# Edge-gather schedule unrolled at build time, with gather indices taken straight from the source table instead of a staged copy

A Trainium2 kernel in raw Bass, reviewed for correctness before it was run.

## The reference

~~~python
import numpy as np
import jax
import jax.numpy as jnp
def _softmax(x, axis=-1):
    return jax.nn.softmax(x, axis=axis)
def _gelu(x):
    return jax.nn.gelu(x, approximate=True)
def _silu(x):
    return jax.nn.silu(x)
def _sigmoid(x):
    return jax.nn.sigmoid(x)
def _layernorm(x, axis=-1, eps=1e-05):
    m = jnp.mean(x, axis=axis, keepdims=True)
    v = jnp.var(x, axis=axis, keepdims=True)
    return (x - m) / jnp.sqrt(v + eps)
def _scatter_add(tgt, idx, src, axis=0):
    return tgt.at[idx].add(src)
def _segment_sum(src, seg, n):
    return jax.ops.segment_sum(src, seg, n)
kernel_name = 'mk_gps_d1_gnn_r32_3e2af1'
def setup_inputs(seed: int=0):
    np.random.seed(seed)
    _w = jnp.asarray
    def _rec_inputs():
        import jax
        import jax.numpy as jnp
        _gk = jax.random.key(seed)
        x = -8.776e-05 + 1 * jax.random.normal(jax.random.fold_in(_gk, 1), (3125, 256), jnp.float32)
        src = jax.random.randint(jax.random.fold_in(_gk, 2), (50000,), 0, 3125, jnp.int32)
        dst = jnp.minimum((3125 * jax.random.uniform(jax.random.fold_in(_gk, 3), (50000,)) ** 2.0).astype(jnp.int32), 99999)
        _o = jnp.argsort(dst, stable=True)
        src = src[_o]
        dst = dst[_o]
        edge_type_8 = jax.random.randint(jax.random.fold_in(_gk, 12), (50000,), 0, 8, jnp.int32)
        return (x, src, dst, edge_type_8)
    x, src, dst, edge_type_8 = _rec_inputs()
    def _L0_gnn_setup():
        import jax, jax.numpy as jnp
        import numpy as np
        N_NODES = 625
        N_EDGES = 20000
        D = 256
        N_RELS = 8
        N_BASES = 4
        LN_EPS = 1e-05
        key = jax.random.key(seed)
        ks = jax.random.split(key, 8)
        node_feats = jax.random.normal(ks[0], (N_NODES, D), dtype=jnp.float32)
        src = jax.random.randint(ks[1], (N_EDGES,), 0, N_NODES, dtype=jnp.int32)
        dst = jax.random.randint(ks[2], (N_EDGES,), 0, N_NODES, dtype=jnp.int32)
        edge_types = jax.random.randint(ks[3], (N_EDGES,), 0, N_RELS, dtype=jnp.int32)
        basis = jax.random.normal(ks[4], (N_BASES, D, D), dtype=jnp.float32) * (1.0 / np.sqrt(D))
        comp = jax.random.normal(ks[5], (N_RELS, N_BASES), dtype=jnp.float32) * (1.0 / np.sqrt(N_BASES))
        loop_w = jax.random.normal(ks[6], (D, D), dtype=jnp.float32) * (1.0 / np.sqrt(D))
        h_bias = jnp.zeros((D,), dtype=jnp.float32)
        ln_gamma = jnp.ones((D,), dtype=jnp.float32)
        ln_beta = jnp.zeros((D,), dtype=jnp.float32)
        return {'node_feats': node_feats, 'src': src, 'dst': dst, 'edge_types': edge_types, 'basis': basis, 'comp': comp, 'loop_w': loop_w, 'h_bias': h_bias, 'ln_gamma': ln_gamma, 'ln_beta': ln_beta}
    _L0_gnn_all = _L0_gnn_setup()
    _L0_gnn_in = {k: v for k, v in _L0_gnn_all.items() if k in ('basis', 'comp', 'loop_w', 'h_bias', 'ln_gamma', 'ln_beta')}
    del _L0_gnn_all
    def _L0_mix_setup():
        import jax, jax.numpy as jnp
        import numpy as np
        BN_EPS = 1e-05
        key = jax.random.key(seed)
        ks = jax.random.split(key, 4)
        B, N, D = (8, 256, 256)
        outD = 256
        s = 1.0 / np.sqrt(D)
        return {'feature': jax.random.normal(ks[0], (B, N, D), dtype=jnp.float32), 'W_qk': jax.random.normal(ks[1], (2, D, D), dtype=jnp.float32) * s, 'b_qk': jnp.zeros((2, D), dtype=jnp.float32), 'W_v': jax.random.normal(ks[2], (D, outD), dtype=jnp.float32) * s, 'b_v': jnp.zeros((outD,), dtype=jnp.float32), 'gamma': jnp.ones((D,), dtype=jnp.float32), 'beta': jnp.zeros((D,), dtype=jnp.float32)}
    _L0_mix_all = _L0_mix_setup()
    _L0_mix_in = {k: v for k, v in _L0_mix_all.items() if k in ('W_qk', 'b_qk', 'W_v', 'b_v', 'gamma', 'beta')}
    del _L0_mix_all
    def _L0_ffn_setup():
        import jax, jax.numpy as jnp
        import numpy as np
        B, K, D = (512, 16, 256)
        E = 32
        H = int(D * 0.25)
        key = jax.random.key(seed)
        ks = jax.random.split(key, 7)
        d_rs = D ** (-0.5)
        h_rs = H ** (-0.5)
        x = jax.random.normal(ks[0], (B, K, D), dtype=jnp.float32)
        router_w = jax.random.uniform(ks[1], (E, D), jnp.float32, -d_rs, d_rs)
        router_b = jax.random.uniform(ks[2], (E,), jnp.float32, -d_rs, d_rs)
        W1 = jax.random.uniform(ks[3], (E, D, H), jnp.float32, -h_rs, h_rs)
        b1 = jax.random.uniform(ks[4], (E, H), jnp.float32, -h_rs, h_rs)
        W2 = jax.random.uniform(ks[5], (E, H, D), jnp.float32, -d_rs, d_rs)
        b2 = jax.random.uniform(ks[6], (E, D), jnp.float32, -d_rs, d_rs)
        return {'x': x, 'router_w': router_w, 'router_b': router_b, 'W1': W1, 'b1': b1, 'W2': W2, 'b2': b2}
    _L0_ffn_all = _L0_ffn_setup()
    _L0_ffn_in = {k: v for k, v in _L0_ffn_all.items() if k in ('router_w', 'router_b', 'W1', 'b1', 'W2', 'b2')}
    del _L0_ffn_all
    return {'x': x, 'src': src, 'dst': dst, 'edge_type_8': edge_type_8, 'L0_gnn_basis': _L0_gnn_in['basis'], 'L0_gnn_comp': _L0_gnn_in['comp'], 'L0_gnn_loop_w': _L0_gnn_in['loop_w'], 'L0_gnn_h_bias': _L0_gnn_in['h_bias'], 'L0_gnn_ln_gamma': _L0_gnn_in['ln_gamma'], 'L0_gnn_ln_beta': _L0_gnn_in['ln_beta'], 'L0_mix_W_qk': _L0_mix_in['W_qk'], 'L0_mix_b_qk': _L0_mix_in['b_qk'], 'L0_mix_W_v': _L0_mix_in['W_v'], 'L0_mix_b_v': _L0_mix_in['b_v'], 'L0_mix_gamma': _L0_mix_in['gamma'], 'L0_mix_beta': _L0_mix_in['beta'], 'L0_ffn_router_w': _L0_ffn_in['router_w'], 'L0_ffn_router_b': _L0_ffn_in['router_b'], 'L0_ffn_W1': _L0_ffn_in['W1'], 'L0_ffn_b1': _L0_ffn_in['b1'], 'L0_ffn_W2': _L0_ffn_in['W2'], 'L0_ffn_b2': _L0_ffn_in['b2']}
def reference(x, src, dst, edge_type_8, L0_gnn_basis, L0_gnn_comp, L0_gnn_loop_w, L0_gnn_h_bias, L0_gnn_ln_gamma, L0_gnn_ln_beta, L0_mix_W_qk, L0_mix_b_qk, L0_mix_W_v, L0_mix_b_v, L0_mix_gamma, L0_mix_beta, L0_ffn_router_w, L0_ffn_router_b, L0_ffn_W1, L0_ffn_b1, L0_ffn_W2, L0_ffn_b2):
    import jax
    import jax.numpy as jnp
    def _L0_gnn_ref(node_feats, src, dst, edge_types, basis, comp, loop_w, h_bias, ln_gamma, ln_beta):
        import jax, jax.numpy as jnp
        import numpy as np
        N_NODES = 625
        N_EDGES = 20000
        D = 256
        N_RELS = 8
        N_BASES = 4
        LN_EPS = 1e-05
        W = jnp.einsum('rb,bio->rio', comp, basis)
        h_all = jnp.einsum('ni,rio->nro', node_feats, W)
        msgs = h_all[src, edge_types]
        agg = jax.ops.segment_sum(msgs, dst, num_segments=node_feats.shape[0])
        rgcn_out = agg + node_feats @ loop_w + h_bias
        h = jax.nn.gelu(rgcn_out + node_feats, approximate=False)
        mu = jnp.mean(h, axis=-1, keepdims=True)
        var = jnp.mean(jnp.square(h - mu), axis=-1, keepdims=True)
        return (h - mu) * jax.lax.rsqrt(var + LN_EPS) * ln_gamma + ln_beta
    def _L0_mix_ref(feature, W_qk, b_qk, W_v, b_v, gamma, beta):
        import jax, jax.numpy as jnp
        import numpy as np
        BN_EPS = 1e-05
        QK = jnp.einsum('bnd,kde->bkne', feature, W_qk) + b_qk[None, :, None, :]
        value = jnp.einsum('bnd,de->bne', feature, W_v) + b_v
        query = QK[:, 0]
        key = QK[:, 1]
        sm = jax.nn.softmax(key, axis=1)
        lam = jnp.einsum('bnd,bne->bde', sm, value)
        mean = jnp.mean(lam, axis=(0, 2), keepdims=True)
        var = jnp.var(lam, axis=(0, 2), keepdims=True)
        bn = (lam - mean) * jax.lax.rsqrt(var + BN_EPS)
        bn = bn * gamma[None, :, None] + beta[None, :, None]
        return jnp.einsum('bnd,bde->bne', query, bn)
    def _L0_ffn_ref(x, router_w, router_b, W1, b1, W2, b2):
        import jax, jax.numpy as jnp
        import numpy as np
        B, K, D = (512, 16, 256)
        E = 32
        H = int(D * 0.25)
        xf = x.reshape(-1, D)
        logits = xf @ router_w.T + router_b
        idx = jnp.argmax(logits, axis=-1)
        w1t = jnp.take(W1, idx, axis=0)
        h = jnp.einsum('nd,ndh->nh', xf, w1t) + jnp.take(b1, idx, axis=0)
        h = jax.nn.relu(h)
        w2t = jnp.take(W2, idx, axis=0)
        out = jnp.einsum('nh,nhd->nd', h, w2t) + jnp.take(b2, idx, axis=0)
        out = jax.nn.relu(out)
        return out.reshape(x.shape)
    xn = _layernorm(x, axis=-1)
    x = x + _L0_gnn_ref(xn, src, dst, edge_type_8, L0_gnn_basis, L0_gnn_comp, L0_gnn_loop_w, L0_gnn_h_bias, L0_gnn_ln_gamma, L0_gnn_ln_beta) + _L0_mix_ref(xn[None], L0_mix_W_qk, L0_mix_b_qk, L0_mix_W_v, L0_mix_b_v, L0_mix_gamma, L0_mix_beta)[0]
    x = x + _L0_ffn_ref(_layernorm(x, axis=-1)[None], L0_ffn_router_w, L0_ffn_router_b, L0_ffn_W1, L0_ffn_b1, L0_ffn_W2, L0_ffn_b2)[0]
    return x
_drawn_inputs = setup_inputs
def setup_inputs(seed=0):
    import zlib
    import numpy as np
    out = dict(_drawn_inputs(seed))
    spreads = {'L0_gnn_h_bias': (0.0, 0.8),
     'L0_gnn_ln_gamma': (1.0, 0.6),
     'L0_gnn_ln_beta': (0.0, 0.8),
     'L0_mix_b_qk': (0.0, 0.1),
     'L0_mix_b_v': (0.0, 0.1),
     'L0_mix_gamma': (1.0, 0.2),
     'L0_mix_beta': (0.0, 0.1)}
    factors = {'L0_gnn_loop_w': 3.042,
     'L0_ffn_router_w': 6.974,
     'L0_ffn_router_b': 8.0,
     'L0_ffn_W1': 8.0,
     'L0_ffn_b1': 8.0,
     'L0_ffn_W2': 6.644,
     'L0_ffn_b2': 43.756}
    for name, (base, spread) in spreads.items():
        noise = np.random.default_rng([zlib.crc32(name.encode()), seed]).standard_normal(out[name].shape)
        drawn = base * np.exp(spread * noise) if base else spread * noise
        out[name] = jnp.asarray(drawn.astype(out[name].dtype))
    for name, factor in factors.items():
        out[name] = (out[name] * factor).astype(out[name].dtype)
    return out
~~~

## The kernel before

This version passed the check below.

Parts that the change does not touch are left out, as marked.

~~~python
from contextlib import ExitStack
import concourse.bass as bass
from concourse import mybir
from concourse.bass import ds
P = 128
N, D, E = 3125, 256, 50000
R, B, X, H = 8, 4, 32, 64
KD = D // P
NT = -(-N // P)
LAST = N - (NT - 1) * P
NPAD = NT * P
WIN = 36
PAIR = 2
OCT = 8
NOCT = -(-E // (P * OCT))
ETAB = (NOCT + 1) * OCT
ROWG = 4
WROW = ROWG // PAIR
NWIN = ETAB // PAIR
TG = P // R
TC = ETAB // TG
CB = 512 // (TG * B)
PAIRS = (NT - 1) // 2
MAXO = PAIRS // 2
NZ = NOCT - (MAXO + 2 * PAIRS + 6)
LATE = NT - NZ
SLOT_TILES = X + (N - X) // P
GROUPS, GT = 5, NT // 5
GA = 3
EPS = 1e-5
FT = 4
FG = 2
ROW = 2 * D + 1
POS_PARTS = (slice(0, 5), slice(5, NT))
ROUND = float(1 << 23)
NOWHERE = 1 << 20
assert OCT == 4 * PAIR and ETAB % ROWG == 0 and NT % GROUPS == 0 and PAIRS % 2 == 0 and 2 * LATE <= NT
assert SLOT_TILES % (FG * FT) == 0 and SLOT_TILES // FG <= 2 * NZ + 2
ALU = mybir.AluOpType
ACT = mybir.ActivationFunctionType
AX = mybir.AxisListType
# ... lines 42 to 56 left out
def gps_layer(nc, x, src_t, type_rows, dst_t, dst_rows, basis, comp, loop_w, h_bias, ln_gamma, ln_beta,
              w_qk, b_qk, w_v, b_v, bn_gamma, bn_beta, router_w, router_b, w1, b1_t, w2, b2, relation_of,
              group_mask, out):
    with ExitStack() as ctx:
        def sb(name, shape, dt=F32):
            return ctx.enter_context(nc.sbuf_tensor(name, shape, dt))
        def sem(name):
            return ctx.enter_context(nc.semaphore(name))
        xn_d = nc.dram_tensor("xn_d", [N, D], F32).ap()
        bounds_d = nc.dram_tensor("bounds_d", [2, NWIN], I32).ap()
        early_d = nc.dram_tensor("early_d", [NT, P, 2 * D], F32).ap()
        slots_d = nc.dram_tensor("slots_d", [SLOT_TILES * P, ROW], F32).ap()
# ... lines 69 to 71 left out
        xn_raw = both[:, 0:NT * (D + 1)]
        xn = xn_raw.rearrange("p (t f) -> p t f", f=D + 1)
        xnt = both[:, NT * (D + 1):NT * ROW].rearrange("p (k n) -> p k n", n=NPAD)
        token = both[:, :].rearrange("p (t f) -> p t f", f=ROW)
        x2n, x2 = token[:, :, 0:D], token[:, :, D:2 * D]
        gath = sb("gath", [P, OCT, D])
        wmat = sb("wmat", [P, OCT, B, WIN])
        hit = sb("hit", [P, OCT // 2, WIN])
        rel = sb("rel", [P, ETAB])
        wts = sb("wts", [P, B, ETAB])
        src_i = sb("src_i", [P, ETAB], I32)
        dst_i = sb("dst_i", [P, ETAB], I32)
        idx_st = sb("idx_st", [P, OCT], I32)
        base_row = sb("base_row", [1, NWIN], I32)
        comp_rep = sb("comp_rep", [P, B])
        comp_diag = sb("comp_diag", [P, TG, B])
        comp3 = sb("comp3", [P, 3, TG * B], BF16)
        rel_of = sb("rel_of", [P, 1])
        gath_flat = gath[:, :, :].rearrange("p a f -> p (a f)")
        base_bc = gath_flat[:, OCT * D - NWIN:OCT * D].bitcast(I32)
        type_g = acc_raw[:, 0:TC * P].bitcast(I32)
        type_hot = gath_flat[:, 0:TC * P // 2].bitcast(BF16)
        dstr_i = gath_flat[:, 3 * ETAB:3 * ETAB + ROWG * P].bitcast(I32)
        wk_et = sb("wk_et", [P, 2 * KD * D])
        wk = wk_et[:, 0:KD * D].rearrange("p (k f) -> p k f", k=KD)
# ... lines 97 to 107 left out
        ones_row = sb("ones_row", [1, P])
        iota_i = wmat[:, 0, :, :].rearrange("p b w -> p (b w)")[:, 0:P].bitcast(I32)
        iota = sb("iota", [P, P])
        empty = sb("empty", [P, ROW])
# ... lines 112 to 142 left out
        ps = [ctx.enter_context(nc.psum_tensor(f"ps{i}", [P, 512], F32)) for i in range(8)]
# ... lines 144 to 165 left out
        turned = sem("turned")
        xnt_ready = sem("xnt_ready")
        types_loaded = sem("types_loaded")
        hot_ready = sem("hot_ready")
        wts_mult = sem("wts_mult")
        wts_ready = sem("wts_ready")
        v_own = Tally(sem("v_own"))
        p_own = Tally(sem("p_own"))
        empty_made = sem("empty_made")
        numbered = sem("numbered")
        slots_cleared = sem("slots_cleared")
        rwt_turned = sem("rwt_turned")
        rwt_ready = sem("rwt_ready")
        loopw_ready = sem("loopw_ready")
        gathered = [sem(f"gathered{k}") for k in range(OCT)]
        slots_taken = sem("slots_taken")
        idx_staged = sem("idx_staged")
        multiplied = sem("multiplied")
        hit_built = sem("hit_built")
        wmat_built = sem("wmat_built")
        added = sem("added")
        acc_zeroed = sem("acc_zeroed")
        flag_ready = sem("flag_ready")
        max_mult = sem("max_mult")
        max_done = sem("max_done")
        shift_cols = sem("shift_cols")
        shift_turned = sem("shift_turned")
        shift_ready = sem("shift_ready")
        st_copied = sem("st_copied")
# ... lines 195 to 260 left out
        EI = len(early_in)
# ... lines 262 to 287 left out
        ex_f = rel[:, 6 * X:6 * X + SLOT_TILES]
        pos_i = sb("pos_i", [P, NT], I32)
        ex_i = sb("ex_i", [P, SLOT_TILES + FT], I32)
        at = 0
        w1_sb = acc_raw[:, at:at + X * KD * H].rearrange("p (e k h) -> p e k h", k=KD, h=H)
        at += X * KD * H
        w2_sb = acc_raw[0:H + 1, at:at + X * D]
        at += X * D
        b1_sb = acc_raw[0:H, at:at + X]
        at += X
        f_x = acc_raw[:, at:at + FG * FT * ROW].rearrange("p (s f) -> p s f", f=ROW)
        at += FG * FT * ROW
        f_ys = acc_raw[:, at:at + FG * FT * D].rearrange("p (s f) -> p s f", f=D)
        f_xts = gath[:, FT:2 * FT, :]
        f_id = gath_flat[:, 0:FG * FT].bitcast(I32)
        w1_flat = w1_sb.rearrange("p e k h -> p (e k h)")
        f_w = wm_flat[:, 0:FT * KD * H].rearrange("p (s h) -> p s h", s=FT)
        f_hts = wm_flat[0:H + 1, FT * KD * H:FT * KD * H + FT * P].rearrange("p (s n) -> p s n", n=P)
        block = ctx.enter_context(nc.Block())
        def edge_schedule(eng, octet):
            with eng.Fori(0, MAXO) as i:
                octet(i, "max", i)
            q = MAXO
            octet(q, "max_last", None)
            octet(q + 1, "sum_first", None)
            q += 2
            with eng.Fori(0, PAIRS - 1) as i:
                octet(i + q, "sum", i)
            q += PAIRS - 1
            octet(q, "sum_last", PAIRS - 1)
            octet(q + 1, "small_a", None)
            octet(q + 2, "small_b", None)
            octet(q + 3, "small_c", None)
            q += 4
            with eng.Fori(0, PAIRS) as i:
                octet(i + q, "early", i)
            q += PAIRS
            octet(q, "early_last", None)
            q += 1
            with eng.Fori(0, NZ) as i:
                octet(i + q, "product", i)
            assert q + NZ == NOCT
        def row_values(eng, row, greatest):
            return nc.values_load_multi_w_load_instructions(row, engines=(eng.engine,), min_val=0, max_val=greatest)[1]
        @block.sync
        def _(sp):
            sp.dma_start(dstr_i[0:ETAB // ROWG, :], dst_rows.rearrange("(r g) e -> r (g e)", g=ROWG)).then_inc(rows_loaded, 16)
            for g in range(GROUPS):
                full = GT if g < GROUPS - 1 else GT - 1
                a = g * GT * P
                if g == GROUPS - 1:
                    sp.wait_ge(pad_zeroed, 1)
# ... lines 340 to 378 left out
            def early_tiles(i, last=False):
                for j in range(2):
# ... lines 381 to 384 left out
                    if not last:
                        sp.dma_start(xin[:, j, :], x[ds(2 * P * i + P * (j + 2), P), :]).then_inc(xin_loaded[j], 16)
                    elif j == 0:
                        sp.dma_start(xin[0:LAST, 0, :], x[(NT - 1) * P:N, :]).then_inc(xin_loaded[0], 16)
# ... lines 389 to 403 left out
            sp.wait_ge(empty_made, 2)
            sp.wait_ge(early_stored[0], 16 * (PAIRS + 1))
            sp.wait_ge(early_stored[1], 16 * PAIRS)
            sp.wait_ge(early_mult, NT + 1)
            for t in range(NT):
                if t == 4:
                    with sp.Fori(0, SLOT_TILES // FG) as i:
                        sp.wait_ge(z_part, i + 1)
                        sp.dma_start(slots_d[ds(i * FG * P, FG * P), :].rearrange("(a p) f -> p a f", p=P),
                                     empty[:, :].unsqueeze(1).to_broadcast([P, FG, ROW])).then_inc(slots_cleared, 16)
                    sp.wait_ge(multiplied, OCT * (NOCT + 1))
                if t >= EI:
                    sp.wait_ge(x2_done, t - EI + 1)
# ... lines 417 to 425 left out
            with sp.Fori(0, SLOT_TILES // (FG * FT) - 1) as i:
                for s in range(FG * FT):
                    sp.wait_ge(f_y, FG * FT * i + s + FT + 1)
                    sp.dma_start(f_x[:, s, :], slots_d[ds((FG * FT * i + FG * FT + s) * P, P), :]).then_inc(f_in[s], 16)
            for s in range(FG * FT):
                sp.wait_ge(f_stored[s], 16 * SLOT_TILES // (FG * FT))
        @block.gpsimd
        def _(pool):
# ... lines 434 to 440 left out
            g.memset(empty[:, 0:2 * D], 0.0).then_inc(empty_made, 1)
            g.memset(empty[:, 2 * D:ROW].bitcast(I32), NOWHERE).then_inc(empty_made, 1)
            at = p_own.mark(g.iota(iota_i[:, :], pattern=[[1, P]], base=0, channel_multiplier=0))
            g.iota(reach[:, :], pattern=[[P, NZ], [0, OCT // PAIR]], base=P, channel_multiplier=0).then_inc(consts_made, 1)
            pool.wait_ge(p_own.sem, at)
            g.affine_select(out=ident[:, :], in_=ident[:, :], compare_op=ALU.not_equal, fill=1.0, base=0,
                            pattern=[[-1, P]], channel_multiplier=1).then_inc(consts_made, 1)
            g.affine_select(out=identb[:, :], in_=identb[:, :], compare_op=ALU.not_equal, fill=1.0, base=0,
                            pattern=[[-1, P]], channel_multiplier=1).then_inc(consts_made, 1)
            g.affine_select(out=before[:, :], in_=before[:, :], compare_op=ALU.is_gt, fill=0.0, base=0,
                            pattern=[[1, P]], channel_multiplier=-1).then_inc(consts_made, 1)
            g.tensor_copy(iota[:, :], iota_i[:, :]).then_inc(consts_made, 1)
            g.memset(acc_raw[:, TC * P:], 0.0).then_inc(acc_zeroed, 1)
            pool.wait_ge(xn_stored, 16 * (GROUPS + 1))
            pool.wait_ge(rel_ready, 1)
            def octet(q, beside, i):
                for k in range(OCT):
                    if k % (OCT // 2) == 0:
                        pool.wait_ge(idx_staged, 2 * q + 2 * k // OCT + 1)
                    pool.wait_ge(multiplied, OCT * q + k + 1)
                    pool.sem_inc(slots_taken, 1)
                    g.indirect_dma_start(gath[:, k, :], None, xn_d,
                                         bass.IndirectOffsetOnAxis(ap=idx_st[:, k:k + 1], axis=0)).then_inc(gathered[k], 16)
            edge_schedule(pool, octet)
            pool.wait_ge(flag_ready, 2)
            far = pool.value_load(flag[0:1, 0:1], min_val=0, max_val=1)
            with pool.If(far > 0):
                pool.wait_ge(multiplied, OCT * (NOCT + 1))
                pool.wait_ge(idx_staged, 2 * (NOCT + 1))
                with pool.Fori(0, NOCT * OCT) as t:
                    pool.wait_ge(slow_step, (2 * NT + 2) * t + 1)
                    g.tensor_copy(idx_st[:, 0:1], src_i[:, ds(t, 1)]).then_inc(slow_idx, 1)
                    pool.wait_ge(slow_idx, t + 1)
                    pool.sem_inc(slots_taken, 1)
                    g.indirect_dma_start(gath[:, 0, :], None, xn_d,
                                         bass.IndirectOffsetOnAxis(ap=idx_st[:, 0:1], axis=0)).then_inc(slow_gath, 16)
                    pool.wait_ge(slow_gath, 16 * t + 16)
            pool.wait_ge(c_copied, NT)
            g.iota(token[:, :, 2 * D:ROW].bitcast(I32), pattern=[[P, NT], [0, 1]], base=0, channel_multiplier=1).then_inc(numbered, 1)
            for t in range(1, NT + 4):
                pool.wait_ge(var_ab, within(t) + within(t - 3))
# ... lines 482 to 503 left out
            with pool.Fori(0, SLOT_TILES // (FG * FT)) as i:
                for s in range(FG * FT):
                    pool.wait_ge(f_numbers, FG * FT * i + s + 1)
                    pool.wait_ge(f_y, FG * FT * i + s + FT + 1)
                    pool.sem_inc(slots_taken, 1)
                    g.indirect_dma_start(out, bass.IndirectOffsetOnAxis(ap=f_id[:, s:s + 1], axis=0),
                                         f_ys[:, s, :], None, bounds_check=N - 1, oob_is_err=False).then_inc(f_stored[s], 16)
        @block.scalar
        def _(act):
# ... lines 513 to 516 left out
            act.dma_start(type_g, type_rows.rearrange("(g a c) e -> g a (c e)", g=TG, a=1).to_broadcast([TG, R, TC * P])).then_inc(types_loaded, 16)
            act.dma_start(dst_i[:, :], dst_t).then_inc(tables_loaded, 16)
            act.dma_start(src_i[:, :], src_t).then_inc(tables_loaded, 16)
            act.wait_ge(eps_made, 1)
            def xnt_out(w):
                n = 2 * P if w < PAIRS else P
                act.wait_ge(turned, w + 1)
                s.copy(xnt[:, :, 2 * P * w:2 * P * w + n],
                       ps_mix[w % 2][:, :].rearrange("p (k n) -> p k n", k=KD)[:, :, 0:n]).then_inc(xnt_ready, 1)
            for g in range(GROUPS):
                act.wait_ge(var_ready, g + 1)
                s.activation(rstd[:, g * GT:(g + 1) * GT], mv[:, g * GT:(g + 1) * GT, 1], ACT.Sqrt, bias=eps_col[:, :]).then_inc(std_ready, 1)
                act.wait_ge(rstd_ready, g + 1)
                for t in range(g * GT, g * GT + GA):
                    s.activation(xn[:, t, 0:D], xn[:, t, 0:D], ACT.Identity, bias=nmr[:, t:t + 1], scale=rstd[:, t:t + 1]).then_inc(ln_act, 1)
                if g == 1:
                    for w in pairs_within(g - 1):
                        xnt_out(w)
                if g == 2:
                    act.wait_ge(tables_loaded, 32)
                    s.copy(idx_st[:, :], src_i[:, 0:OCT]).then_inc(idx_staged, 2)
            for n, c in enumerate(range(0, TC, CB)):
                w = min(CB, TC - c)
                act.wait_ge(wts_mult, n + 1)
                s.copy(wts[:, :, :].rearrange("p b (g c) -> p c g b", g=TG)[:, c:c + w, :, :],
                       ps_edge[n][:, 0:w * TG * B].rearrange("p (c g b) -> p c g b", c=w, b=B)).then_inc(wts_ready, 1)
            for g in range(1, GROUPS):
                for w in pairs_within(g):
                    xnt_out(w)
            act.wait_ge(rwt_turned, 1)
            s.copy(rwt[:, :, :], ps_sum[0][:, 0:KD * X].rearrange("p (k e) -> p k e", k=KD)).then_inc(rwt_ready, 1)
            def stage_idx(q, half):
                w = OCT // 2
                for k in range(half * w, half * w + w):
                    act.wait_ge(gathered[k], 16 * q + 16)
                s.copy(idx_st[:, half * w:half * w + w], src_i[:, ds(OCT * q + OCT + half * w, w)]).then_inc(idx_staged, 1)
            def octet(q, beside, i):
                if beside in ("sum", "sum_last"):
                    act.wait_ge(keyed, 2 * i + 1)
                    for j in range(2):
                        s.copy(xst[:, j, :, :], xnt[:, :, ds(2 * P * i + P * j, P)]).then_inc(st_copied, 1)
                if beside == "sum_first":
                    s.copy(xst[:, 0, :, :], xnt[:, :, (NT - 1) * P:NT * P]).then_inc(st_copied, 1)
                if beside == "early":
                    act.wait_ge(early_mult, 2 * i + 1)
                    for j in range(2):
                        s.copy(xst[:, j, :, :], xnt[:, :, ds(2 * P * i + P * j, P)]).then_inc(c_copied, 1)
                if beside == "early_last":
                    act.wait_ge(early_mult, 2 * PAIRS + 1)
                    s.copy(xst[:, 0, :, :], xnt[:, :, (NT - 1) * P:NT * P]).then_inc(c_copied, 1)
                if beside == "product":
                    act.wait_ge(added, KD * (OCT // PAIR * q + 4))
                    act.wait_ge(z_part, 2 * i + 1)
                    s.copy(zst[0], acc[:, 0:B, ds(P * i, P)]).then_inc(z_staged, 1)
                    act.wait_ge(z_part, 2 * i + 2)
                    s.copy(zst[1], acc[:, B:2 * B, ds(P * i, P)]).then_inc(z_staged, 1)
                def first(j):
                    if beside in ("sum", "sum_last"):
                        act.wait_ge(summed, 2 * i + 1)
                        act.wait_ge(keyed, 2 * i + j + 2)
                        s.activation(et[:, j, :], ps_mix[j][:, 0:D], ACT.Exp).then_inc(exped, 1)
                    if beside == "early":
                        act.wait_ge(early_mult, 2 * i + j + 2)
                        act.wait_ge(eout_free, 2 * i + j + 1)
                        s.copy(eout[:, j, 0:D], ps_mix[j][:, 0:D]).then_inc(pre_out, 1)
                stage_idx(q, 0)
                if beside == "small_b":
                    act.wait_ge(var_ready, GROUPS + 1)
                    s.activation(rstd[:, 0:KD], mv[:, 0:KD, 1], ACT.Sqrt, bias=eps_col[:, :]).then_inc(std_ready, 1)
                first(0)
                if beside == "sum_first":
                    act.wait_ge(keyed, 1)
                    s.activation(et[0:LAST, 0, :], ps_mix[0][0:LAST, 0:D], ACT.Exp).then_inc(exped, 1)
                if beside == "early_last":
                    act.wait_ge(early_mult, NT + 1)
                    act.wait_ge(eout_free, NT)
                    s.copy(eout[0:LAST, 0, 0:D], ps_mix[0][0:LAST, 0:D]).then_inc(pre_out, 1)
                if beside in ("sum", "sum_last", "early"):
                    stage_idx(q, 1)
                    first(1)
                if beside == "small_c":
                    act.wait_ge(m_mult, 1)
                    s.copy(cmat[:, :, D:2 * D], ps_mix[0][:, :].rearrange("p (k f) -> p k f", k=KD)).then_inc(m_copied, 1)
                if beside not in ("sum", "sum_last", "early"):
                    stage_idx(q, 1)
                if beside == "product":
                    act.wait_ge(z_part, 2 * i + 4)
                    s.copy(x2n[:, ds(i, 1), :], ps_mix[0][:, 0:D].rearrange("p (a f) -> p a f", a=1)).then_inc(z_out, 1)
                if beside == "small_a":
                    act.wait_ge(s_turned, 2)
                    s.copy(tnt, ps_mix[0][:, :].rearrange("p (k d) -> p k d", k=KD)).then_inc(s_copied, 1)
                    s.copy(wqt, ps_mix[1][:, :].rearrange("p (m i) -> p m i", m=KD)).then_inc(s_copied, 1)
            act.sem_inc(pre_out, 2)
            act.sem_inc(z_out, 1)
            edge_schedule(act, octet)
            act.wait_ge(z_out, NZ + 1)
            act.wait_ge(flag_ready, 2)
            redo = act.value_load(flag[0:1, 1:2], min_val=0, max_val=1)
            with act.If(redo > 0):
                for t in range(NZ):
                    act.wait_ge(z_redone, t + 1)
                    s.copy(x2n[:, t, :], ps[t % 2][:, 0:D]).then_inc(z_out, 1)
                act.wait_ge(z_out, 2 * NZ + 1)
            act.sem_inc(z_ready, 1)
            for t in range(NT + 9):
                a = t - 6
                if 0 <= a < NT:
                    act.wait_ge(t_turned, a + 1)
                    if a >= 2:
                        act.wait_ge(logits_mult, a - 1)
                    s.copy(x2nt[:, a % 2, :, 0:rows(a)],
                           ps[2 + a % 2][:, 0:KD * P].rearrange("p (k n) -> p k n", k=KD)[:, :, 0:rows(a)]).then_inc(t_copied, 1)
                if t < NT:
# ... lines 630 to 634 left out
                if t < 2 * LATE and t % 2 == 1:
                    j = t // 2
                    act.wait_ge(z_mult, j + 1)
                    s.copy(x2n[0:rows(NZ + j), NZ + j, :], ps[j % 2][0:rows(NZ + j), 0:D]).then_inc(z_ready, 1)
                b = t - 9
                if 0 <= b < NT:
                    act.wait_ge(ranked, b + 1)
                    s.copy(rk[:, b, :], ps[6 + b % 2][:, 0:X]).then_inc(rank_out, 1)
            act.wait_ge(expert_ready, 1)
            act.wait_ge(ffn_loaded, 64)
            for f, e in enumerate(row_values(act, ex_i[0:1, 0:FT], X - 1)):
                s.copy(f_w[:, f, :], w1_flat[:, ds(e * (KD * H), KD * H)]).then_inc(f_w1, 1)
            with act.Fori(0, SLOT_TILES // (FG * FT)) as body:
                for g in range(FG):
                    i = FG * body + g
                    for f in range(FT):
                        act.wait_ge(f_turned, FT * i + f + 1)
                        s.copy(f_xts[:, f, :], ps[f][:, 0:D]).then_inc(f_xt, 1)
                    for f, e in enumerate(row_values(act, ex_i[0:1, ds(FT * i + FT, FT)], X - 1)):
                        act.wait_ge(f_hid, FT * i + f + 1)
                        s.copy(f_w[:, f, :], w1_flat[:, ds(e * (KD * H), KD * H)]).then_inc(f_w1, 1)
        @block.tensor
        def _(pe):
# ... lines 658 to 660 left out
            def turn(w):
# ... lines 662 to 664 left out
                if w >= 2:
                    pe.wait_ge(xnt_ready, w - 1)
                for j, t in enumerate(tiles):
                    for k in range(KD):
# ... lines 669 to 687 left out
            ins.then_inc(rwt_turned, 1)
            pe.wait_ge(xnt_ready, PAIRS + 1)
            pe.wait_ge(rwt_ready, 1)
            pe.wait_ge(loopw_ready, 1)
            def edges(q, quarter):
# ... lines 693 to 696 left out
                for m in range(KD):
                    for k in pair:
                        if m == 0:
                            pe.wait_ge(gathered[k], 16 * q + 16)
                        ins = t_.matmul(ps_edge[quarter][:, m * B * WIN:(m + 1) * B * WIN], gath[:, k, m * P:(m + 1) * P],
                                        wmat[:, k, :, :].rearrange("p b w -> p (b w)"), start=k == pair[0], stop=k == pair[-1])
# ... lines 703 to 713 left out
            def weigh(j, tile, n, start, stop):
# ... lines 715 to 717 left out
                ins.then_inc(summed, 1)
            def early(j, n):
                for k in range(KD):
                    t_.matmul(ps_mix[j][0:n, :], xst[:, j, k, 0:n], cmat[:, k, :], start=k == 0, stop=False)
# ... lines 722 to 758 left out
            def piece(quarter, beside, i):
# ... lines 760 to 765 left out
                elif beside == "max_last" and quarter < 2:
                    pe.wait_ge(max_done, 2 * PAIRS + quarter + 1)
                    key_max(quarter, (NT - 1) * P, LAST)
                elif beside == "max_last" and quarter == 3:
# ... lines 770 to 800 left out
                elif beside == "early" and quarter in (0, 2):
                    pe.wait_ge(c_copied, 2 * i + j + 1)
                    pe.wait_ge(pre_out, 2 * i + j + 1)
                    pe.wait_ge(mix_out, 2 * i + j + 1)
                    early(j, P)
                elif beside == "early_last" and quarter == 0:
                    pe.wait_ge(c_copied, NT)
                    pe.wait_ge(pre_out, NT)
                    pe.wait_ge(mix_out, NT)
                    early(0, LAST)
            def product(quarter, i):
                m = quarter // 2
                if quarter == 0:
                    pe.wait_ge(z_out, i + 1)
                if quarter % 2 == 0:
                    pe.wait_ge(basis_loaded[m], 16)
                    pe.wait_ge(z_staged, 2 * i + m + 1)
                for b in range(quarter % 2 * B // 2, (quarter % 2 + 1) * B // 2):
                    ins = t_.matmul(ps_mix[0][:, 0:D], zst[m][:, b, :], basis_sb[m][:, b, :],
                                    start=m == b == 0, stop=m == KD - 1 and b == B - 1)
                if quarter % 2 == 1:
                    ins.then_inc(z_part, 1)
            def octet(q, beside, i):
                for quarter in range(4):
                    edges(q, quarter)
                    piece(quarter, beside, i)
            edge_schedule(pe, octet)
            pe.wait_ge(flag_ready, 2)
            far = pe.value_load(flag[0:1, 0:1], min_val=0, max_val=1)
            with pe.If(far > 0):
                with pe.Fori(0, NOCT * OCT) as t:
                    pe.wait_ge(slow_gath, 16 * t + 16)
                    pe.sem_inc(slow_seen, 1)
                    with pe.Fori(0, NT) as w:
                        pe.wait_ge(slow_built, NT * t + w + 1)
                        for m in range(KD):
                            ins = t_.matmul(ps_edge[m][:, :], gath[:, 0, m * P:(m + 1) * P], far_w4,
                                            start=True, stop=True)
                        ins.then_inc(slow_mult, 1)
# ... lines 840 to 847 left out
            redo = pe.value_load(flag[0:1, 1:2], min_val=0, max_val=1)
            with pe.If(redo > 0):
                for t in range(NZ):
                    pe.wait_ge(z_out, NZ + max(t, 1))
                    for m in range(KD):
                        ins = product_half(t, m, t, P)
# ... lines 854 to 893 left out
            with pe.Fori(0, SLOT_TILES // (FG * FT)) as body:
                for g in range(FG):
# ... lines 896 to 910 left out
                    for f, e in enumerate(row_values(pe, ex_i[0:1, ds(FT * i, FT)], X - 1)):
                        pe.wait_ge(f_relu, FT * i + f + 1)
                        t_.matmul(ps[FT + f][:, 0:D], f_hts[:, f, :], w2_sb[:, ds(e * D, D)], start=True, stop=True).then_inc(f_out, 1)
        @block.vector
        def _(v):
# ... lines 916 to 966 left out
            v.wait_ge(bounds_loaded, 48)
            v.wait_ge(tables_loaded, 32)
            d.tensor_tensor(rel[:, :].rearrange("p (w j) -> p w j", j=PAIR), dst_i[:, :].rearrange("p (w j) -> p w j", j=PAIR),
                            base_bc.unsqueeze(2).to_broadcast([P, NWIN, PAIR]), ALU.subtract).then_inc(rel_ready, 1)
            v.wait_ge(consts_made, 7)
            v.wait_ge(rel_ready, 1)
            v.wait_ge(wts_ready, -(-TC // CB))
            def build_hit(q, half):
                w = OCT // 2
                n = 2 * q + half
                cut = ds(OCT * q + half * w, w) if not isinstance(q, int) else slice(OCT * q + half * w, OCT * q + half * w + w)
                v.wait_ge(wmat_built, n) if not isinstance(q, int) or n > 0 else None
                d.tensor_tensor(hit[:, :, :], rel[:, cut].unsqueeze(2).to_broadcast([P, w, WIN]),
                                iota[:, 0:WIN].unsqueeze(1).to_broadcast([P, w, WIN]), ALU.is_equal).then_inc(hit_built, 1)
            def build_weights(q, half):
                w = OCT // 2
                n = 2 * q + half
                cut = ds(OCT * q + half * w, w) if not isinstance(q, int) else slice(OCT * q + half * w, OCT * q + half * w + w)
                if not isinstance(q, int) or q > 0:
                    v.wait_ge(multiplied, OCT * q + half * w + w)
                v.wait_ge(hit_built, n + 1)
                d.tensor_tensor(wmat[:, half * w:half * w + w, :, :], hit[:, :, :].unsqueeze(2).to_broadcast([P, w, B, WIN]),
# ... lines 989 to 1004 left out
            v.sem_inc(mix_out, 2)
            def add_edges(q, half, bases):
                for w in range(half * OCT // PAIR // 2, (half + 1) * OCT // PAIR // 2):
                    v.wait_ge(multiplied, OCT * q + PAIR * (w + 1) + OCT)
# ... lines 1009 to 1016 left out
            def reduce_max(i, m, n):
                v.wait_ge(max_mult, 2 * i + m + 1)
                d.tensor_reduce(top[:, ds(2 * i + m, 1)], ps_mix[m][:, 0:n], AX.X, ALU.max).then_inc(max_done, 1)
            def early_out(i, j):
                v.wait_ge(early_mult, 2 * i + j + 2)
# ... lines 1022 to 1025 left out
            def split3(ncol, at):
# ... lines 1027 to 1035 left out
                return d.tensor_copy(parts[:, 0:ncol, 2], rest[:, 1, 0:ncol])
            def octet(q, beside, i):
                bases = row_values(v, base_row[0:1, ds(OCT // PAIR * q, OCT // PAIR)], N - 1)
                if beside == "product":
# ... lines 1040 to 1044 left out
                elif beside == "max_last":
                    reduce_max(PAIRS, 0, LAST)
                    reduce_max(PAIRS, 1, LAST)
                    v.wait_ge(max_done, 2 * PAIRS + 4)
                    at = v_own.mark(d.tensor_reduce(cols[:, 4:4 + KD], top[:, :].rearrange("p (i m) -> p m i", m=KD), AX.X, ALU.max))
                    own(at)
# ... lines 1051 to 1056 left out
                elif beside == "early_last":
                    v.wait_ge(early_mult, NT + 1)
                    v.wait_ge(pre_out, NT + 2)
                    v.wait_ge(eout_free, NT)
                    v.wait_ge(xin_loaded[0], 16 * (PAIRS + 1))
                    d.tensor_tensor(eout[0:LAST, 0, D:2 * D], ps_mix[0][0:LAST, D:2 * D], xin[0:LAST, 0, :], ALU.add).then_inc(mix_out, 1)
                elif beside == "small_a":
# ... lines 1064 to 1100 left out
                elif beside == "max_last":
                    v.wait_ge(shift_turned, 1)
                    d.tensor_copy(shift3[:, :], ps_sum[0][0:3, 0:D]).then_inc(shift_ready, 1)
                elif beside == "early":
                    early_out(i, 1)
                elif beside == "small_c":
                    v.wait_ge(bias_turned, 1)
                    d.tensor_copy(bias3[:, :], ps_sum[1][0:3, :]).then_inc(bias_ready, 1)
            at = v_own.mark(d.tensor_reduce(high[0:1, 0:1], span_row[:, :], AX.X, ALU.max))
            own(at)
            d.tensor_scalar(flag[:, 0:1], high[0:1, 0:1], float(WIN - 1), None, ALU.is_gt).then_inc(flag_ready, 1)
            at = v_own.mark(d.tensor_tensor(reach[:, :], base_row[0:1, (NOCT - NZ) * OCT // PAIR:NOCT * OCT // PAIR], reach[:, :], ALU.subtract))
            own(at)
            at = v_own.mark(d.tensor_reduce(late[:, 0:1], reach[:, :], AX.X, ALU.min))
            own(at)
            at = v_own.mark(d.tensor_scalar(late[:, 1:2], late[:, 0:1], 0.0, None, ALU.is_lt))
            own(at)
            v.wait_ge(flag_ready, 1)
            d.tensor_tensor(flag[:, 1:2], late[:, 1:2], flag[:, 0:1], ALU.max).then_inc(flag_ready, 1)
            edge_schedule(v, octet)
            v.wait_ge(flag_ready, 2)
            v.wait_ge(added, KD * (NOCT * OCT // PAIR + 4))
            far = v.value_load(flag[0:1, 0:1], min_val=0, max_val=1)
            far_w = cols[:, 0:B]
            far_dst = cols[:, 5:6]
            sgath = hit[:, :, :].rearrange("p a w -> p (a w)")[:, 0:P]
            with v.If(far > 0):
                v.wait_ge(multiplied, OCT * (NOCT + 1))
                v.sem_inc(slow_step, 1)
                with v.Fori(0, NOCT * OCT) as t:
                    a = (2 * NT + 2) * t
                    v.wait_ge(slow_step, a + 1)
                    for b in range(B):
                        ins = d.scalar_tensor_tensor(far_w[:, b:b + 1], rel[:, ds(t, 1)], float(WIN), wts[:, b, ds(t, 1)], ALU.is_ge, ALU.mult)
                    d.tensor_copy(far_dst, dst_i[:, ds(t, 1)]).then_inc(slow_step, 1)
                    with v.Fori(0, NT) as w:
                        v.wait_ge(slow_step, a + 2 * w + 2)
                        d.tensor_scalar(sgath, iota[:, :], far_dst, None, ALU.is_equal).then_inc(slow_step, 1)
# ... lines 1139 to 1157 left out
            for t in range(NT + 8):
                a, a2, b, b2, c = t - 1, t - 2, t - 4, t - 5, t - 8
                j = t % 2
                if t < NT:
                    n = rows(t)
                    v.wait_ge(z_ready, 1 if t < NZ else t - NZ + 2)
                    v.wait_ge(early_loaded[t % EI], 16 * (t // EI + 1))
                    if t >= 2:
# ... lines 1166 to 1250 left out
            def relus(body, first=False):
                for g in range(FG):
                    i = FG * body + g
                    for f, e in enumerate(row_values(v, ex_i[0:1, ds(FT * i, FT)] if not first else ex_i[0:1, FT * i:FT * i + FT], X - 1)):
                        v.wait_ge(f_hid, FT * i + f + 1)
                        d.tensor_scalar(f_hts[0:H, f, :], ps[FT + f][0:H, 0:P], b1_sb[:, ds(e, 1)], 0.0, ALU.add, ALU.max).then_inc(f_relu, 1)
                    for f in range(FT):
                        v.wait_ge(f_out, FT * i + f + 1)
                        if not first:
                            v.wait_ge(f_stored[FT * g + f], 16 * body)
                        d.tensor_copy(f_id[:, FT * g + f:FT * g + f + 1], f_x[:, FT * g + f, 2 * D:ROW].bitcast(I32)).then_inc(f_numbers, 1)
                        d.scalar_tensor_tensor(f_ys[:, FT * g + f, :], ps[FT + f][:, 0:D], 0.0, f_x[:, FT * g + f, D:2 * D],
                                               ALU.max, ALU.add).then_inc(f_y, 1)
# ... lines 1264 to 1266 left out
_INS = ["x", "src_t", "type_rows", "dst_t", "dst_rows", "L0_gnn_basis", "L0_gnn_comp", "L0_gnn_loop_w", "L0_gnn_h_bias",
# ... lines 1268 to 1285 left out
def kernel(**inputs):
# ... lines 1287 to 1292 left out
    for name in _INS:
        a = laid[name]
        arrays[f"in_{name}"] = a
        args.append(nc.dram_tensor(f"in_{name}", a.shape, mybir.dt.from_np(a.dtype), kind="ExternalInput").ap())
    args.append(nc.dram_tensor("out_0", (N, D), F32, kind="ExternalOutput").ap())
# ... lines 1298 to 1301 left out
~~~

## The change

The 49 edge octets were issued through runtime loops, so ScalarE had to copy each octet's source indices into the small fixed tile `idx_st` for the GpSimd gathers. This version unrolls `edge_schedule` in Python. Every column of `src_i` is then known at build time and serves directly as the indirect DMA's offset operand. ScalarE loses the staging copies and their waits on `gathered`, the `idx_staged` semaphore disappears, and the loop branches go away on four engines. Two waits (`tables_loaded` on GpSimd, `xnt_ready` on ScalarE) replace ordering that the staging used to supply.

~~~diff
--- before.py
+++ after.py
@@ -80,9 +80,9 @@
         rel = sb("rel", [P, ETAB])
         wts = sb("wts", [P, B, ETAB])
         src_i = sb("src_i", [P, ETAB], I32)
         dst_i = sb("dst_i", [P, ETAB], I32)
-        idx_st = sb("idx_st", [P, OCT], I32)
+        idx_st = sb("idx_st", [P, 1], I32)
         base_row = sb("base_row", [1, NWIN], I32)
         comp_rep = sb("comp_rep", [P, B])
         comp_diag = sb("comp_diag", [P, TG, B])
         comp3 = sb("comp3", [P, 3, TG * B], BF16)
@@ -178,9 +178,8 @@
         rwt_ready = sem("rwt_ready")
         loopw_ready = sem("loopw_ready")
         gathered = [sem(f"gathered{k}") for k in range(OCT)]
         slots_taken = sem("slots_taken")
-        idx_staged = sem("idx_staged")
         multiplied = sem("multiplied")
         hit_built = sem("hit_built")
         wmat_built = sem("wmat_built")
         added = sem("added")
@@ -303,29 +302,29 @@
         w1_flat = w1_sb.rearrange("p e k h -> p (e k h)")
         f_w = wm_flat[:, 0:FT * KD * H].rearrange("p (s h) -> p s h", s=FT)
         f_hts = wm_flat[0:H + 1, FT * KD * H:FT * KD * H + FT * P].rearrange("p (s n) -> p s n", n=P)
         block = ctx.enter_context(nc.Block())
-        def edge_schedule(eng, octet):
-            with eng.Fori(0, MAXO) as i:
+        def edge_schedule(octet):
+            for i in range(MAXO):
                 octet(i, "max", i)
             q = MAXO
             octet(q, "max_last", None)
             octet(q + 1, "sum_first", None)
             q += 2
-            with eng.Fori(0, PAIRS - 1) as i:
+            for i in range(PAIRS - 1):
                 octet(i + q, "sum", i)
             q += PAIRS - 1
             octet(q, "sum_last", PAIRS - 1)
             octet(q + 1, "small_a", None)
             octet(q + 2, "small_b", None)
             octet(q + 3, "small_c", None)
             q += 4
-            with eng.Fori(0, PAIRS) as i:
+            for i in range(PAIRS):
                 octet(i + q, "early", i)
             q += PAIRS
             octet(q, "early_last", None)
             q += 1
-            with eng.Fori(0, NZ) as i:
+            for i in range(NZ):
                 octet(i + q, "product", i)
             assert q + NZ == NOCT
         def row_values(eng, row, greatest):
             return nc.values_load_multi_w_load_instructions(row, engines=(eng.engine,), min_val=0, max_val=greatest)[1]
@@ -451,23 +450,21 @@
                             pattern=[[1, P]], channel_multiplier=-1).then_inc(consts_made, 1)
             g.tensor_copy(iota[:, :], iota_i[:, :]).then_inc(consts_made, 1)
             g.memset(acc_raw[:, TC * P:], 0.0).then_inc(acc_zeroed, 1)
             pool.wait_ge(xn_stored, 16 * (GROUPS + 1))
+            pool.wait_ge(tables_loaded, 32)
             pool.wait_ge(rel_ready, 1)
             def octet(q, beside, i):
                 for k in range(OCT):
-                    if k % (OCT // 2) == 0:
-                        pool.wait_ge(idx_staged, 2 * q + 2 * k // OCT + 1)
                     pool.wait_ge(multiplied, OCT * q + k + 1)
                     pool.sem_inc(slots_taken, 1)
                     g.indirect_dma_start(gath[:, k, :], None, xn_d,
-                                         bass.IndirectOffsetOnAxis(ap=idx_st[:, k:k + 1], axis=0)).then_inc(gathered[k], 16)
-            edge_schedule(pool, octet)
+                                         bass.IndirectOffsetOnAxis(ap=src_i[:, OCT * q + k:OCT * q + k + 1], axis=0)).then_inc(gathered[k], 16)
+            edge_schedule(octet)
             pool.wait_ge(flag_ready, 2)
             far = pool.value_load(flag[0:1, 0:1], min_val=0, max_val=1)
             with pool.If(far > 0):
                 pool.wait_ge(multiplied, OCT * (NOCT + 1))
-                pool.wait_ge(idx_staged, 2 * (NOCT + 1))
                 with pool.Fori(0, NOCT * OCT) as t:
                     pool.wait_ge(slow_step, (2 * NT + 2) * t + 1)
                     g.tensor_copy(idx_st[:, 0:1], src_i[:, ds(t, 1)]).then_inc(slow_idx, 1)
                     pool.wait_ge(slow_idx, t + 1)
@@ -531,11 +528,8 @@
                     s.activation(xn[:, t, 0:D], xn[:, t, 0:D], ACT.Identity, bias=nmr[:, t:t + 1], scale=rstd[:, t:t + 1]).then_inc(ln_act, 1)
                 if g == 1:
                     for w in pairs_within(g - 1):
                         xnt_out(w)
-                if g == 2:
-                    act.wait_ge(tables_loaded, 32)
-                    s.copy(idx_st[:, :], src_i[:, 0:OCT]).then_inc(idx_staged, 2)
             for n, c in enumerate(range(0, TC, CB)):
                 w = min(CB, TC - c)
                 act.wait_ge(wts_mult, n + 1)
                 s.copy(wts[:, :, :].rearrange("p b (g c) -> p c g b", g=TG)[:, c:c + w, :, :],
@@ -544,19 +538,15 @@
                 for w in pairs_within(g):
                     xnt_out(w)
             act.wait_ge(rwt_turned, 1)
             s.copy(rwt[:, :, :], ps_sum[0][:, 0:KD * X].rearrange("p (k e) -> p k e", k=KD)).then_inc(rwt_ready, 1)
-            def stage_idx(q, half):
-                w = OCT // 2
-                for k in range(half * w, half * w + w):
-                    act.wait_ge(gathered[k], 16 * q + 16)
-                s.copy(idx_st[:, half * w:half * w + w], src_i[:, ds(OCT * q + OCT + half * w, w)]).then_inc(idx_staged, 1)
             def octet(q, beside, i):
                 if beside in ("sum", "sum_last"):
                     act.wait_ge(keyed, 2 * i + 1)
                     for j in range(2):
                         s.copy(xst[:, j, :, :], xnt[:, :, ds(2 * P * i + P * j, P)]).then_inc(st_copied, 1)
                 if beside == "sum_first":
+                    act.wait_ge(xnt_ready, PAIRS + 1)
                     s.copy(xst[:, 0, :, :], xnt[:, :, (NT - 1) * P:NT * P]).then_inc(st_copied, 1)
                 if beside == "early":
                     act.wait_ge(early_mult, 2 * i + 1)
                     for j in range(2):
@@ -578,9 +568,8 @@
                     if beside == "early":
                         act.wait_ge(early_mult, 2 * i + j + 2)
                         act.wait_ge(eout_free, 2 * i + j + 1)
                         s.copy(eout[:, j, 0:D], ps_mix[j][:, 0:D]).then_inc(pre_out, 1)
-                stage_idx(q, 0)
                 if beside == "small_b":
                     act.wait_ge(var_ready, GROUPS + 1)
                     s.activation(rstd[:, 0:KD], mv[:, 0:KD, 1], ACT.Sqrt, bias=eps_col[:, :]).then_inc(std_ready, 1)
                 first(0)
@@ -591,15 +580,12 @@
                     act.wait_ge(early_mult, NT + 1)
                     act.wait_ge(eout_free, NT)
                     s.copy(eout[0:LAST, 0, 0:D], ps_mix[0][0:LAST, 0:D]).then_inc(pre_out, 1)
                 if beside in ("sum", "sum_last", "early"):
-                    stage_idx(q, 1)
                     first(1)
                 if beside == "small_c":
                     act.wait_ge(m_mult, 1)
                     s.copy(cmat[:, :, D:2 * D], ps_mix[0][:, :].rearrange("p (k f) -> p k f", k=KD)).then_inc(m_copied, 1)
-                if beside not in ("sum", "sum_last", "early"):
-                    stage_idx(q, 1)
                 if beside == "product":
                     act.wait_ge(z_part, 2 * i + 4)
                     s.copy(x2n[:, ds(i, 1), :], ps_mix[0][:, 0:D].rearrange("p (a f) -> p a f", a=1)).then_inc(z_out, 1)
                 if beside == "small_a":
@@ -607,9 +593,9 @@
                     s.copy(tnt, ps_mix[0][:, :].rearrange("p (k d) -> p k d", k=KD)).then_inc(s_copied, 1)
                     s.copy(wqt, ps_mix[1][:, :].rearrange("p (m i) -> p m i", m=KD)).then_inc(s_copied, 1)
             act.sem_inc(pre_out, 2)
             act.sem_inc(z_out, 1)
-            edge_schedule(act, octet)
+            edge_schedule(octet)
             act.wait_ge(z_out, NZ + 1)
             act.wait_ge(flag_ready, 2)
             redo = act.value_load(flag[0:1, 1:2], min_val=0, max_val=1)
             with act.If(redo > 0):
@@ -823,9 +809,9 @@
             def octet(q, beside, i):
                 for quarter in range(4):
                     edges(q, quarter)
                     piece(quarter, beside, i)
-            edge_schedule(pe, octet)
+            edge_schedule(octet)
             pe.wait_ge(flag_ready, 2)
             far = pe.value_load(flag[0:1, 0:1], min_val=0, max_val=1)
             with pe.If(far > 0):
                 with pe.Fori(0, NOCT * OCT) as t:
@@ -1116,9 +1102,9 @@
             at = v_own.mark(d.tensor_scalar(late[:, 1:2], late[:, 0:1], 0.0, None, ALU.is_lt))
             own(at)
             v.wait_ge(flag_ready, 1)
             d.tensor_tensor(flag[:, 1:2], late[:, 1:2], flag[:, 0:1], ALU.max).then_inc(flag_ready, 1)
-            edge_schedule(v, octet)
+            edge_schedule(octet)
             v.wait_ge(flag_ready, 2)
             v.wait_ge(added, KD * (NOCT * OCT // PAIR + 4))
             far = v.value_load(flag[0:1, 0:1], min_val=0, max_val=1)
             far_w = cols[:, 0:B]
~~~

## The check

The check is the build for the chip, then a run in the instruction-level simulator with its race detector on. The run must end, and the outputs must be finite and agree with the reference within bounds. The ways it can end:

A. it passes
B. a data race: two accesses to the same memory (SBUF, PSUM or DRAM) that nothing orders, a PSUM bank conflict among them
C. a semaphore race: a wait that different increments can meet, or an increment or clear that is not ordered with a wait and can change what the wait sees
D. deadlock or hang: instructions wait on each other for ever, whether the build finds the cycle, the simulator stops, or the run times out
E. NaN or inf turns up in an output or on the way
F. wrong values: finite, but they differ from the reference by more than the check allows
G. a read of memory that was never written or still holds another tile's data, or an access out of bounds
H. the build refuses the kernel: no space, an operand or instruction that the hardware rules do not allow, or a check of the builder such as low-precision accumulation
I. the chip stops the program with an error

## The review, before the run

**Schedule arithmetic.** E=50000 gives NOCT=49, ETAB=400, PAIRS=12, MAXO=6, NZ=13. The unrolled octets are 6+1+1+11+1+3+12+1+13 = 49, which agrees with the assert. All four callers use the new signature. The largest gather column is 8·48+7 = 391, inside 400.

**src_i.** The ScalarE queue's DMA writes it and the gathers now read it. `pool.wait_ge(tables_loaded, 32)` needs both table DMAs complete, since each adds 16. The operand is still a [P,1] column, only with a longer row pitch.

**gath.** Gather (q,k) waits for `multiplied >= 8q+k+1`. The start value is 8, so this is PE's last read of slot k in octet q-1. PE had already waited for `gathered[k] >= 16q` before that read. Each `gathered[k]` therefore has one DMA in flight, and no later DMA can fill an earlier count. The aliases `base_bc` and `type_hot` in `gath` stay guarded: `base_bc` by `rel_ready`, and `type_hot` by the initial `multiplied`. The old first `idx_staged` increment came before the relation weights, so it never guarded `type_hot`.

**Lost ordering into ScalarE.** `stage_idx` used to hold ScalarE behind each octet's gathers. Without it, ScalarE goes straight to `sum_first`.
- There it reads `xnt`, which it wrote itself. The Trainium skill page on VectorE's perf modes says a same-engine read after write is not made safe by program order, and shows this for a ScalarE case too. The new `act.wait_ge(xnt_ready, PAIRS + 1)` covers all 13 windows, and so the later `sum` and `early` copies as well.
- `xst` in `sum` waits for `keyed >= 2i+1`, the last read of both halves.
- `et` waits for `summed >= 2i+1`.
- `tnt` and `wqt` wait for `s_turned`, and `cmat` for `m_mult`.
- `xst` in `early` waits for `early_mult >= 2i+1`; at i=0 the preceding `m_mult` wait also orders it.
- `zst` waits for `added >= KD*(4q+4)`, meaning every add before octet q, and for `z_part`.

**Lost ordering out of ScalarE.** PE used to inherit ScalarE progress through `idx_staged` and the gathers. Direct semaphores remain, among them `exped`, `st_copied`, `s_copied`, `m_copied`, `c_copied`, `pre_out`, `z_staged` and `z_out`. The first product write to `ps_mix[0]` passes `z_out >= 1` at once. It still waits for `z_staged`, which ScalarE raises after its `early_last` read. VectorE's `early_last` read of that bank comes before the adds ScalarE waits on. For the final `eout` tile, `pre_out` reaches 2+24+1 = NT+2, exactly VectorE's wait.

**acc.** ScalarE reads columns P·i onwards before VectorE adds the windows of that octet and the later ones. The `reach` test keeps those windows apart or selects the redo path, and that logic is unchanged. PE cannot pass a product octet without `z_staged`.

**Integer q and i.** `build_hit` and `build_weights` already branch on `isinstance(q, int)` and skip only the first-use wait. The octet that prepares q+1=49 slices columns 392–399, in range. Most other paths already saw integers through `max_last` and `sum_last`.

**Slow path.** `idx_st` is now written only by GpSimd. The `slow_idx` and `slow_gath` waits order its write, its use and the next write.

**Deadlock.** The change removes waits and adds two whose increments come earlier in program order or from unconditional DMAs. PE and VectorE need nothing from ScalarE during the max octets, so its early block on `keyed >= 1` is harmless.

**Numerics.** Indices, products and addition order are the same.

**Least trusted.** First, the `sum_first` write to `xst`, which now happens much earlier; its allocation is not shown, and storage shared with something live in the max phase would race. Second, 49×4 base values on VectorE, which need register reuse. Eleven emitted octets, the FFN loads and the loop counters already made about 70 values, and each base value dies within its octet, so reuse appears to exist.

Chances: A 79%, B 8%, C 2%, D 3%, E 1%, F 1%, G 1%, H 5%, I 0%.

Forecast: A

## The result

The version passed the check. It also gave the right result on a Trainium2 chip.

## An earlier try

An earlier version of this change failed with a data race:

~~~text
RaceCondition: Single-core race (core 0)
READ(both) without proper synchronization with prior op WRITE(both) which is Activation instruction #43, but this READ is only synchronized with Activation instructions through #41.
Prior Instruction I-2934 : ACT TensorCopy wait:S[turned]>=13 out=[dt.float32@both_set+9497:[[12825, 128], [3200, 2], [1, 128]]] in=[dt.float32@ps4_set:[[512, 128], [256, 2], [1, 128]]]  update:S[xnt_ready]++1
Current Instruction I-2939 : ACT TensorCopy out=[dt.float32@xst_set:[[512, 128], [1, 256]]] in=[dt.float32@both_set+9497:[[12825, 128], [3200, 2], [1, 128]]]  update:S[st_copied]++1
~~~

From that version to this one:

~~~diff
--- before.py
+++ after.py
@@ -539,18 +539,19 @@
                     xnt_out(w)
             act.wait_ge(rwt_turned, 1)
             s.copy(rwt[:, :, :], ps_sum[0][:, 0:KD * X].rearrange("p (k e) -> p k e", k=KD)).then_inc(rwt_ready, 1)
             def octet(q, beside, i):
                 if beside in ("sum", "sum_last"):
                     act.wait_ge(keyed, 2 * i + 1)
                     for j in range(2):
                         s.copy(xst[:, j, :, :], xnt[:, :, ds(2 * P * i + P * j, P)]).then_inc(st_copied, 1)
                 if beside == "sum_first":
+                    act.wait_ge(xnt_ready, PAIRS + 1)
                     s.copy(xst[:, 0, :, :], xnt[:, :, (NT - 1) * P:NT * P]).then_inc(st_copied, 1)
                 if beside == "early":
                     act.wait_ge(early_mult, 2 * i + 1)
                     for j in range(2):
                         s.copy(xst[:, j, :, :], xnt[:, :, ds(2 * P * i + P * j, P)]).then_inc(c_copied, 1)
                 if beside == "early_last":
                     act.wait_ge(early_mult, 2 * PAIRS + 1)
                     s.copy(xst[:, 0, :, :], xnt[:, :, (NT - 1) * P:NT * P]).then_inc(c_copied, 1)
                 if beside == "product":
~~~

## Why

The main change is to ordering. The index copies that were removed also acted as synchronisation for ScalarE, and the earlier try shows where that mattered.

**ScalarE rereading `xnt`.** In the version before, ScalarE's second octet ran `act.wait_ge(gathered[k], 16 * q + 16)` with q=1, so it waited for 32. That gather had waited for `multiplied` to reach 9+k. The waits on `multiplied` imply a start value of 8, set in lines left out, so 9 comes from PE's first octet. PE enters that octet only after `pe.wait_ge(xnt_ready, PAIRS + 1)`. ScalarE thus learned through gather, PE and semaphore that its own `xnt` copies had completed.

With `stage_idx` gone, ScalarE has nothing to do in the max octets. After the `rwt` copy it goes straight to `sum_first`. `rwt_turned` does not help, because PE raises it before it waits for `xnt_ready` to reach PAIRS + 1.

The race message fits this. Offset 9497 is 25·257 + 3072, which is the last window, w=12, and column (NT-1)·P = 3072 is what `sum_first` reads. The writer waited `turned` >= 13. Before that turn PE had waited `xnt_ready` >= w-1 = 11, so ScalarE knew only that the windows up to 10 were complete. If windows 10, 11 and 12 are Activation instructions #41, #42 and #43, that is the printed gap exactly.

The line that cures it is `act.wait_ge(xnt_ready, PAIRS + 1)`. There are 13 windows with one increment each, so 13 can only mean that all have completed. The diff between the two tries is this one line. Waiting for PAIRS alone would have left out the window being read (not run).

**`src_i` as gather offsets.** The two table DMAs add 32 to `tables_loaded`. GpSimd waits for that and also for `rel_ready`. VectorE raises `rel_ready` after its own `v.wait_ge(tables_loaded, 32)`, so the order is carried twice. Dropping the new GpSimd wait alone would probably not have broken it (not run).

**`gath` slots.** A gather into slot k for octet q waits for `multiplied` >= 8q+k+1, which, for q of at least 1 and a start value of 8, should be PE's last use of that slot in octet q-1 (the increments are in lines left out). PE waits for `gathered[k]` >= 16q+16 before use. Each slot has its own semaphore and one DMA in flight.

**`xst` at `sum_first`.** This write can now happen much earlier. The race message prints its output as `xst_set` with no offset, while `xnt` appears as an offset into `both_set`. That suggests `xst` has storage of its own. The passing run found no conflict there.

**Staging tiles and PSUM.** The direct semaphores `keyed`, `summed`, `early_mult`, `z_part`, `z_staged` and `pre_out` remain. For the last early tile `pre_out` reaches 2+24+1 = 27 = NT+2, which is what VectorE awaits. How VectorE's `early_last` read precedes the first product write to `ps_mix[0]` depends partly on where `add_edges` is called, in lines left out. The clean run closes it.

**Unrolling.** The octets number 6+1+1+11+1+3+12+1+13 = 49, and the largest gather column is 391 of 400. The build accepted the 49 sets of base values on VectorE.

The evidence does not settle whether the `far` and `redo` branches were taken, so the narrowed `idx_st` on the slow path may be unexercised. It also shows nothing about speed.

## On a chip

The Trainium skill page "VectorE: DVE Perf Modes" reports that a consumer with no semaphore can read a same-engine write stale on trn2, so a right value in the simulator would not by itself show such an order is safe. Here the race detector was on, the wait is in the code, and a chip run gave the right result. Branches that the inputs may not have taken are left open by both runs.

## The review in hindsight

The forecast was right. The deciding step was under "Lost ordering into ScalarE": it treated ScalarE's read of its own `xnt` copies as needing a semaphore and found `act.wait_ge(xnt_ready, PAIRS + 1)` covering all 13 windows. The earlier try, which lacked only that line, failed at exactly that read.

The two places it trusted least, the early `xst` write and register reuse for the base values, were both closed by the build and the run. The review did not note that `rel_ready` already carries the `tables_loaded` order to GpSimd. That is a small omission and does not affect the verdict.

## What to carry to other kernels

When a copy or a stage is removed, list every wait that went with it and ask what else those waits ordered, including an engine's reads of its own earlier writes. Here, in the code printed, the waits on `gathered` had been the only thing telling ScalarE before `sum_first` that its own last `xnt` copies were complete. Check that some wait stands in for such a lost chain, for instance a direct one on the producer's semaphore, and that its count cannot be reached before the last write being read has completed.
